# A change to a kernel

A Trainium2 kernel in raw Bass. Each change is traced through the code before it is run; then its result is given, and at the end why.

## The inputs

From the reference program:

~~~python
kernel_name = 'mk_decoder_postln_d1_seqx_r8_5a9664'
~~~

The reference program's inputs, by name, type and shape:

~~~text
x: float32 [64, 64, 128]
ctx_1024: float32 [64, 64, 128]
L0_attn_mask: bool [4, 256]
L0_attn_W_qk: float32 [128, 1024]
L0_attn_W_v: float32 [128, 128]
L0_attn_W_out: float32 [128, 128]
L0_attn_b_out: float32 [128]
L0_attn_conv: float32 [8, 21]
L0_xattn_w_igate: float32 [4, 384]
L0_xattn_b_igate: float32 [4]
L0_xattn_w_fgate: float32 [4, 384]
L0_xattn_b_fgate: float32 [4]
L0_xattn_ln_weight: float32 [128]
L0_ffn_shared_up: float32 [1, 128, 512]
L0_ffn_shared_down: float32 [1, 512, 128]
L0_ffn_routed_up: float32 [8, 128, 512]
L0_ffn_routed_down: float32 [8, 512, 128]
L0_ffn_router_w: float32 [128, 8]
~~~

## The kernel

This version passes the check below. Parts that the changes do not touch are left out, as marked.

~~~python
import concourse.bass as bass
from concourse import mybir
from contextlib import ExitStack
F32 = mybir.dt.float32
F32R = mybir.dt.float32r
BF16 = mybir.dt.bfloat16
I32 = mybir.dt.int32
ALU = mybir.AluOpType
ACT = mybir.ActivationFunctionType
AX = mybir.AxisListType
P = 128
B, S, D = 64, 64, 128
NT = B * S // P
GT = 4
NG = NT // GT
W = GT * P
H, DQ = 8, 64
DV = D // H
MAXPOS = 10
NH, DH = 4, 32
FF, E = 512, 8
FC = FF // P
FILL_TILES = 2 * NT + E
SLOT_TILES = FILL_TILES - 1
EARLY = 24
IN_LOOP = 56
LATE = SLOT_TILES - EARLY
ROW = D + 2
GATE, DEST = D, D + 1
DUMP = 9
REG = B * S + P
NR = NG // 2
RT = 2 * GT
# ... lines 34 to 39 stand in the diff
    def __call__(self, ins):
        self.n += 1
        ins.then_inc(self.sem, 1)
        self.eng.wait_ge(self.sem, self.base + self.n)
    def start(self, base):
        self.base, self.n = base, 0
def pause(eng, sem, value, passed):
    eng.wait_ge(sem, value)
    eng.sem_inc(passed, 1)
def spread(ap, shape):
    return ap.unsqueeze(len(shape) - 1).broadcast_to(shape)
def decoder_layer(nc, x, ctx_in, w_qk, w_v, w_out, b_out, conv, w_ig, b_ig, w_fg, b_fg, ln_w,
                  sh_up, sh_down, ro_up, ro_down, router_w, out):
    es = ExitStack()
    def sb(name, shape, dt=F32):
        return es.enter_context(nc.sbuf_tensor(name, shape, dt))
    def sem(name):
        return es.enter_context(nc.semaphore(name))
    pair = es.enter_context(nc.psum_tensor("pair", [P, 2, 512], F32))
    bank = [pair[:, n, :] for n in range(2)]
    bank += [es.enter_context(nc.psum_tensor(f"bank{n}", [P, 512], F32)) for n in range(2, 8)]
# ... lines 61 to 68 left out
    x2T = sb("x2T", [P, NT * P])
    wup = sb("wup", [P, E * FF])
    wdn = sb("wdn", [P, E * FC * D])
    sup = sb("sup", [P, FF])
    sdn = sb("sdn", [P, FC, D])
    ident = sb("ident", [P, P])
    identb = sb("identb", [P, P], BF16)
    onesb = sb("onesb", [P, P], BF16)
    trib = sb("trib", [P, P], BF16)
# ... lines 78 to 84 left out
    xT_hi = [sb(f"xT_hi{n}", [P, W], F32R) for n in range(2)]
    xT_lo = [sb(f"xT_lo{n}", [P, W], F32R) for n in range(2)]
# ... lines 87 to 96 left out
    rw = sb("rw", [P, E])
    flip = sb("flip", [S, P])
    xT = sb("xT", [P, W])
    zbuf = sb("zbuf", [P, max(H * W, NT * ROW)])
    z = [a[:, 0:H * W].rearrange("p (h w) -> p h w", h=H) for a in (zbuf, wup)]
# ... lines 102 to 118 left out
    x1T = sb("x1T", [P, W])
    hankel = probT[0:S, :].rearrange("p (h s) -> p h s", h=H)
    xTp = [xT, x1T]
    cT = [sb(f"cT{n}", [P, W]) for n in range(2)]
# ... lines 123 to 156 left out
    lg = sb("lg", [P, RT, E])
    m8 = sb("m8", [P, RT])
    cand = sb("cand", [P, RT, E])
    hot = sb("hot", [P, 2, RT, E])
    hotb = sb("hotb", [P, RT, E], BF16)
    psum_e = sb("psum_e", [P, RT])
    p2nd = sb("p2nd", [P, RT])
# ... lines 164 to 168 left out
    rk = sb("rk", [P, 2, RT, E])
    ext = sb("ext", [P, E, RT + 1])
    cume = sb("cume", [P, E, RT + 1])
    segm = sb("segm", [P, E, RT + 1])
    sl = sb("sl", [P, RT, E])
    sel = sb("sel", [P, 2, RT, E])
    slotf = sb("slotf", [P, 2, RT])
# ... lines 176 to 193 left out
    prefill = x2T[:, 0:DUMP * ROW].rearrange("p (b r) -> p b r", r=ROW)
    shT = [qblk[a][:, :, :, :].rearrange("p n h s -> p (n h s)").rearrange("p (c w) -> p c w", w=W) for a in range(2)]
# ... lines 196 to 203 left out
    y0, y1, fin = (a[:, :].rearrange("p (t d) -> p t d", d=D) for a in (wup, wdn, x2T))
    names = """ld_tok ld_tok1 ld_wqk ld_conv ld_hank hank_ps bias_ok qzero_ok ld_attn ld_small ld_gw ld_wup ld_wdn ld_sh st_cpad cpad_ok
    const_p const_v wq_ok read_ok gwT_ps gw_ok vsteps xT_ps xT_ok xhi_ok xlo_ok
    wqlo_ok z_ps z_ok s_ps v_ps v_ok logit_ok exp_ok pT_ps pT_ok av_ps o_ok oT_ps oT_ok pr_ps
    res_ok stat_ok mv_ok lnv_ok rstd_ok x1_ok asteps cs_ok x1T_ps x1T_ok cT_ps cT_ok g_ps
    vc_ps nrm_ok nsq_ok fabs_ok fexp_ok flog_ok igsteps al_ok rh_ok mrow_ok emx_ok floor_ok qblk_ok
    vals_ok dd_ps decay_ok c_ok u_ps h_ok hsq_ok hva_ok hn_ok hln_ok hrs_ok res1_ok mv1_ok lnv1_ok
    rstd1_ok x2_ok bsteps x2T_ps lg_ps lg_ok lmax_ok lexp_ok tokb_ok lnd_ok fl_ps hlw_ok
    tk_ok x2e_ok shift_ok rsteps hotb_ok rank_ps rk_ok slot_ok cnt_ok toff_ok st_pad iota_ok
    pre_ok shu_ps sh_ok shd_ps shk_ps base_ok xr_ps xrT_ok up_ps wst_ok hT_ok y_ps y_ok passed_pool
    passed_dve passed_act passed_pe mv2_ok lnv2_ok rstd2_ok fina_ok find_ok tot_ps st_fin st_out""".split()
    s = {n: sem(n) for n in names}
    ld_xr = [sem(f"ld_xr{n}") for n in range(NX)]
    sc_y = [sem(f"sc_y{n}") for n in range(4)]
    ld_y = [sem(f"ld_y{n}") for n in range(NG)]
    scat = [sem(f"scat{n}") for n in range(NR)]
    def g4(t):
        return bass.ds(t, GT)
    SH_BANK = [0, 1, 7, 3]
    FIN_BANK = [4, 5, 0, 1, 2, 3, 6, 7]
    A_TILES = [(3, g + 1) for g in range(NG - 3)] + [(4, NG - 2), (0, NG - 2), (4, NG - 1)]
    D_TILES = [(1, g + 1) for g in range(NG - 3)] + [(0, NG - 3), (4, NG - 2), (0, NG - 2)]
    def total(t):
        g, k = t // GT, t % GT
        return bank[FIN_BANK[g]][:, k * D:(k + 1) * D]
    def x_bank(g):
        return bank[4 if g == 0 else 0]
    def c_bank(g):
        return bank[5 if g == 0 else 1]
    block = es.enter_context(nc.Block())
    @block.sync
    def _(sp):
        def load_x(g):
            r = slice(g * GT, g * GT + GT)
            if g > 1:
                sp.wait_ge(s["ld_tok"], 16 * (g - 1))
            sp.dma_start(tok[:, r, :], x_tok[:, r, :]).then_inc(s["ld_tok1" if g == 1 else "ld_tok"], 16)
        sp.dma_start(cin[:, :], conv).then_inc(s["ld_conv"], 16)
        load_x(0)
        sp.dma_start(wqk, w_qk).then_inc(s["ld_wqk"], 16)
        load_x(1)
        sp.dma_start(gw[0:NH, :], w_ig).then_inc(s["ld_gw"], 16)
        sp.dma_start(gw[NH:2 * NH, :], w_fg).then_inc(s["ld_gw"], 16)
        for dst, src in ((bi[:, :], bass.AP(tensor=b_ig.tensor, offset=0, ap=[[0, P // NH], [1, NH], [1, 1]])),
                         (bf[:, :], bass.AP(tensor=b_fg.tensor, offset=0, ap=[[0, P // NH], [1, NH], [1, 1]])),
                         (rw[:, :], router_w),
                         (lnw[:, :], bass.AP(tensor=ln_w.tensor, offset=0, ap=[[0, P], [1, D]]))):
            sp.dma_start(dst, src).then_inc(s["ld_small"], 16)
        sp.wait_ge(s["cpad_ok"], 3)
        sp.dma_start(conv_pad, cpad[:, :]).then_inc(s["st_cpad"], 16)
        sp.wait_ge(s["st_cpad"], 16)
# ... lines 255 to 263 left out
        sp.dma_start(wdn[:, :].rearrange("p (e c h) -> p e c h", e=E, c=FC),
# ... lines 265 to 292 left out
        for b in range(NR // 2):
            sp.wait_ge(scat[b], 16 * 2 * RT)
# ... lines 295 to 303 left out
        for b in range(NR // 2, NR):
            sp.wait_ge(scat[b], 16 * 2 * RT)
# ... lines 306 to 325 left out
    def _(pool):
# ... lines 327 to 339 left out
        st(pool.memset(ident[:, :], 0.0))
        st(pool.affine_select(out=ident[:, :], in_=ident[:, :], compare_op=ALU.not_equal, fill=1.0,
                              base=0, pattern=[[-1, P]], channel_multiplier=1))
        st(pool.tensor_copy(identb[:, :], ident[:, :]))
        st(pool.memset(flip[:, :], 0.0))
        st(pool.affine_select(out=flip[:, :].rearrange("p (a s) -> p a s", a=2), in_=flip[:, :].rearrange("p (a s) -> p a s", a=2),
                              compare_op=ALU.not_equal, fill=1.0, base=1 - S, pattern=[[0, 2], [1, S]], channel_multiplier=1))
        st(pool.memset(causal[:, :], 0.0))
        for a in range(2):
            v = causal[a * S:(a + 1) * S, :].rearrange("p (h s) -> p h s", h=NH)
            st(pool.affine_select(out=v, in_=v, compare_op=ALU.is_ge, fill=-BIG, base=0,
                                  pattern=[[0, NH], [1, S]], channel_multiplier=-1))
        st(pool.memset(trib[:, :], 1.0))
        st(pool.affine_select(out=trib[:, :], in_=trib[:, :], compare_op=ALU.is_gt, fill=0.0, base=0,
                              pattern=[[1, P]], channel_multiplier=-1))
        st(pool.memset(cen[:, :], -1.0 / DH))
        for h in range(NH):
            v = cen[:, h * DH:(h + 1) * DH]
            st(pool.affine_select(out=v, in_=v, compare_op=ALU.is_ge, fill=0.0, base=-h * DH, pattern=[[0, DH]], channel_multiplier=1))
            st(pool.affine_select(out=v, in_=v, compare_op=ALU.is_ge, fill=0.0, base=(h + 1) * DH - 1, pattern=[[0, DH]], channel_multiplier=-1))
        st(pool.tensor_tensor(cen[:, :], cen[:, :], ident[:, :], ALU.add))
        st(pool.iota(io_e[:, :], [[-1, E]], base=E, channel_multiplier=0, allow_small_or_imprecise_dtypes=True))
        st(pool.iota(io_128[:, :], [[P, NT]], base=0, channel_multiplier=0, allow_small_or_imprecise_dtypes=True))
        st(pool.iota(io_reg[:, :], [[REG, E]], base=0, channel_multiplier=0, allow_small_or_imprecise_dtypes=True))
        st(pool.iota(io_full[:, :], [[P, NT]], base=P - 1, channel_multiplier=0, allow_small_or_imprecise_dtypes=True))
        st(pool.iota(io_tau[:, :], [[1, LATE]], base=0, channel_multiplier=0, allow_small_or_imprecise_dtypes=True))
        st(pool.iota(ext[:, :, 0], [[REG, E]], base=0, channel_multiplier=0, allow_small_or_imprecise_dtypes=True))
        st(pool.iota(tkr[:, :, :].bitcast(I32)[:, :, DEST], [[1, NT]], base=0, channel_multiplier=NT))
# ... lines 368 to 371 left out
        pool.iota(prefill[:, :, :].bitcast(I32)[:, :, DEST], [[P, DUMP]], base=2 * B * S,
# ... lines 373 to 386 left out
        def scatter(n):
            t, k = n // 2, n % 2
            g = t // GT
            if n % (2 * GT) == 0:
                pool.wait_ge(s["slot_ok"], g // 2 + 1)
                pool.wait_ge(s["tk_ok"], 16 * (g + 1))
            pool.indirect_dma_start(slots, bass.IndirectOffsetOnAxis(ap=slot[:, k, t:t + 1], axis=0),
                                    (tkr, tk1)[k][:, t, :], None).then_inc(scat[g // 2], 16)
        def in_group(g):
            first = 2 * GT * (g - 5)
            pool.wait_ge(s["dd_ps"], GT * g + 1)
            scatter(first)
            pool.wait_ge(s["dd_ps"], GT * g + 2)
            scatter(first + 1)
            pool.wait_ge(s["dd_ps"], GT * g + 3)
            scatter(first + 2)
            pool.wait_ge(s["u_ps"], GT * g + 1)
            scatter(first + 3)
            pool.wait_ge(s["dd_ps"], GT * g + 4)
            scatter(first + 4)
            pool.wait_ge(s["u_ps"], GT * g + 2)
            scatter(first + 5)
            pool.wait_ge(s["lg_ps"], g - 1)
            scatter(first + 6)
            pool.wait_ge(s["u_ps"], GT * g + 4)
            scatter(first + 7)
        def in_shared(g):
            first = 2 * GT * 3 + 2 + 4 * (g - 1)
            pool.wait_ge(s["shu_ps"], FC * g + 2)
            scatter(first)
            pool.wait_ge(s["shu_ps"], FC * g + FC)
            scatter(first + 1)
            pool.wait_ge(s["shk_ps"], 3 * (g - 1) + 2)
            scatter(first + 2)
            pool.wait_ge(s["shd_ps"], g)
            scatter(first + 3)
        pool.wait_ge(s["s_ps"], NT)
        pool.iota(tk1[:, :, :].bitcast(I32)[:, :, DEST], [[1, NT]], base=B * S, channel_multiplier=NT).then_inc(s["iota_ok"], 1)
        pool.wait_ge(s["iota_ok"], 1)
        for g in range(1, NG + 1):
# ... lines 427 to 437 stand in the diff
        pool.wait_ge(s["shd_ps"], NG)
        scatter(IN_LOOP - 1)
        def rows_out(t, n):
            pause(pool, s["y_ok"], t + 1, s["passed_pool"])
            pool.indirect_dma_start(routed, bass.IndirectOffsetOnAxis(ap=xr[n][:, :].bitcast(I32)[:, DEST:DEST + 1], axis=0),
                                    yr[n % 4][:, :], None).then_inc(sc_y[n % 4], 16)
        for t in range(2 * NX):
            rows_out(t, t % NX)
            if t % 2 == 0 and IN_LOOP + t // 2 < 2 * NT:
                scatter(IN_LOOP + t // 2)
        with pool.Fori(2, SLOT_TILES // NX) as i:
            for n in range(NX):
                rows_out(NX * i + n, n)
        for n in range(SLOT_TILES % NX):
            rows_out(SLOT_TILES - SLOT_TILES % NX + n, n)
    @block.scalar
    def _(act):
        def x_hi(g, q):
            act.wait_ge(s["xT_ok"], g + 1)
            if not isinstance(g, int) or g >= 2:
# ... lines 458 to 479 left out
        def v_evac(g, first):
            act.wait_ge(s["v_ps"], g + 1)
            if not first:
# ... lines 483 to 515 left out
        def group_a(g, q, more, turn=True, first=False, front=False):
            if not first:
# ... lines 518 to 526 left out
            v_evac(g, first)
            pT_evac(g, 0)
            if not first:
# ... lines 530 to 536 left out
            if not first:
# ... lines 538 to 561 left out
        act.preload_act_table_set("natural_log_exp_and_others")
# ... lines 563 to 581 left out
        group_a(0, 0, True, first=True)
# ... lines 583 to 594 left out
        def x2_keep(g):
            act.wait_ge(s["x2T_ps"], g + 1)
            act.activation(x2T[:, g * W:(g + 1) * W], bank[2][:, :], ACT.Copy).then_inc(s["x2e_ok"], 1)
        def probabilities(r):
            act.wait_ge(s["lmax_ok"], r + 1)
            act.activation(lg[:, :, :], lg[:, :, :], ACT.Exp).then_inc(s["lexp_ok"], 1)
# ... lines 601 to 615 left out
        def squares(g):
            for j in range(2):
                act.activation(hsq[:, 8 * j:8 * j + 8, :], heads_of(j), ACT.Square).then_inc(s["hsq_ok"], 1)
# ... lines 619 to 625 left out
        def rsqrt_x(g):
            rsqrt(s["mv1_ok"], GT * g + GT, mv[:, :, 1], lnv[:, :], s["lnv1_ok"], rstd[:, :], s["rstd1_ok"], g + 1)
        def group_b(g):
            now, before, last = 0 <= g < NG, 0 <= g - 1 < NG, 0 <= g - 2 < NG
            after, second = 0 <= g + 1 < NG, 0 <= g + 2 < NG
            if now:
                floors(g)
            if before:
                heads_keep(g - 1)
            if now:
                decays(g, 0)
            if before:
                squares(g - 1)
            if last:
                rsqrt_x(g - 2)
            if now:
                decays(g, 1)
            if after:
                queries(g + 1, 0)
                queries(g + 1, 1)
                gates(g + 1)
                values(g + 1)
            if before:
# ... lines 649 to 654 stand in the diff
            if now:
                decays(g, 3)
            if last:
                x2_keep(g - 2)
            if after:
                maxima(g + 1)
# ... lines 661 to 666 stand in the diff
            if second:
                turned_x(g + 2)
        def x2_high(g):
            if g >= 2:
# ... lines 671 to 676 stand in the diff
        act.wait_ge(s["ld_sh"], 32)
        act.activation(sup_hi[:, :], sup[:, :], ACT.Copy).then_inc(s["xhi_ok"], 1)
        for g in range(1, NG):
# ... lines 680 to 705 stand in the diff
        def gelu(t, n):
            act.wait_ge(s["up_ps"], t + 1)
            act.activation(hT[:, n % 2, :], bank[2 + n % 2][:, :], ACT.Gelu).then_inc(s["hT_ok"], 1)
        with act.Fori(0, SLOT_TILES // 2) as i:
            for n in range(2):
                gelu(2 * i + n, n)
        if SLOT_TILES % 2:
            gelu(SLOT_TILES - 1, 0)
        act.preload_act_table_set("natural_log_exp_and_others")
        def last_rstd(g):
            r = slice(g * GT, g * GT + GT)
            act.wait_ge(s["mv2_ok"], GT * g + GT)
            act.activation(lnf[:, r], mvf[:, r, 1], ACT.Ln, bias=eps[:, 0:1]).then_inc(s["lnv2_ok"], 1)
            act.wait_ge(s["lnv2_ok"], g + 1)
            act.activation(rstdf[:, r], lnf[:, r], ACT.Exp, scale=-0.5).then_inc(s["rstd2_ok"], 1)
        def last_act(g):
            act.wait_ge(s["shift_ok"], min(g + 1, NG - 1))
            for t in range(g * GT, g * GT + A_TILES[g][0]):
                m = act.activation(fin[:, t, :], total(t), ACT.Identity, scale=rstdf[:, t:t + 1], bias=shift[:, t:t + 1])
            m.then_inc(s["fina_ok"], 1)
        last_rstd(0)
# ... lines 727 to 732 left out
    def _(pe):
        mm = pe.matmul
        def warm(n):
            for _ in range(n):
                mm(bank[4][:, 0:P], ident[:, :], ident[:, :], start=True, stop=True)
        def filler(b, n):
            for _ in range(n):
                mm(bank[b][:, 0:P], ident[:, :], ident[:, :], start=True, stop=True)
        def x_turn(g):
# ... lines 742 to 749 left out
            for k in range(GT):
                m = pe.transpose(bank[7][:, k * P:(k + 1) * P], tok[:, g * GT + k, :], ident[:, :])
            m.then_inc(s["xT_ps"], 1)
        def z_mm(g, h):
# ... lines 754 to 758 left out
            mm(bank[4 + h % 2][:, :], wq_hi[:, h, :], xh[:, :], start=True, stop=False)
            mm(bank[4 + h % 2][:, :], wq_lo[:, h, :], xh[:, :], start=False, stop=False)
            mm(bank[4 + h % 2][:, :], wq_hi[:, h, :], xl[:, :], start=False, stop=True).then_inc(s["z_ps"], 1)
        def proj(g, k):
            pe.wait_ge(s["oT_ok"], GT * g + k + 1)
            mm(bank[2 + k % 2][:, 264:264 + D], oT[:, :], wo[:, :], start=True, stop=True).then_inc(s["pr_ps"], 1)
        def out_turn(g, k):
            pe.wait_ge(s["o_ok"], GT * g + k + 1)
            pe.transpose(bank[2 + k % 2][:, 136:136 + P], o[:, :], ident[:, :]).then_inc(s["oT_ps"], 1)
        def scores(g, k):
# ... lines 769 to 773 left out
            for c in range(H // 2):
                for e in range(2):
                    for a in range(2):
                        r, t = slice(e * DQ, (e + 1) * DQ), slice(k * P + a * S, k * P + a * S + S)
                        m = mm(bank[e][a * S:(a + 1) * S, c * S:(c + 1) * S], zg[r, c, t], zg[r, H // 2 + c, t],
                               start=True, stop=True)
            m.then_inc(s["s_ps"], 1)
        def values(g):
            pe.wait_ge(s["xT_ok"], min(g + 2, NG))
            for k in range(GT):
                for a in range(2):
                    for half in range(2):
                        m = mm(bank[7][half * S:(half + 1) * S, k * P + a * 64:k * P + a * 64 + 64],
# ... lines 787 to 790 left out
        def prob_turn(g, k):
            pe.wait_ge(s["exp_ok"], GT * g + k + 1)
            pe.wait_ge(s["pT_ok"], GT * g + k + 1)
            for j in range(4):
                m = pe.transpose(bank[6][:, j * P:(j + 1) * P], prob[:, k, j * P:(j + 1) * P], ident[:, :])
            m.then_inc(s["pT_ps"], 1)
        def heads(g, k):
# ... lines 798 to 801 left out
            for j in range(4):
                for a in range(2):
                    m = mm(bank[2 + k % 2][a * S:(a + 1) * S, j * 34:j * 34 + 34],
# ... lines 805 to 807 left out
        def group_a(g):
            more, first, last = g + 1 < NG, g == 0, g == NG - 1
            scores(g, 0)
            if not first:
# ... lines 812 to 818 left out
            if not first:
# ... lines 820 to 823 left out
            if not first:
# ... lines 825 to 828 left out
            if not first:
# ... lines 830 to 836 left out
            if not first:
# ... lines 838 to 865 left out
        def turn_ctx(g):
# ... lines 867 to 869 left out
            for k in range(GT):
                m = pe.transpose(c_bank(g)[:, k * P:(k + 1) * P], cs[:, k, :], ident[:, :])
            m.then_inc(s["cT_ps"], 1)
        def turn_x(g):
# ... lines 874 to 876 left out
            for k in range(GT):
                m = pe.transpose(x_bank(g)[:, k * P:(k + 1) * P], tok[:, g * GT + k, :], ident[:, :])
            m.then_inc(s["x1T_ps"], 1)
        def centred(g):
            for k in range(GT):
                m = mm(c_bank(g)[:, k * P:(k + 1) * P], cT[g % 2][:, k * P:(k + 1) * P], cen[:, :], start=True, stop=True)
            m.then_inc(s["vc_ps"], 1)
        def gates(g):
# ... lines 885 to 888 left out
            for ty in range(2):
                for n, src in enumerate((xTp[g % 2], cT[g % 2])):
                    for k in range(GT):
                        m = mm(bank[7][k * HR:(k + 1) * HR, ty * P:(ty + 1) * P], wg[n][:, ty, :], src[:, k * P:(k + 1) * P],
# ... lines 893 to 899 left out
        for c in range(3):
            m = pe.transpose(bank[6][:, 8 * c:8 * c + 8], gw[:, c * D:(c + 1) * D], ident[0:8, 0:8])
        m.then_inc(s["gwT_ps"], 1)
        for h in range(H):
# ... lines 904 to 908 left out
            if h == 5:
                pe.wait_ge(s["const_p"], 5)
                pe.wait_ge(s["ld_hank"], 16)
                mm(bank[2][:, :], flip[:, :], hankel.rearrange("p h s -> p (h s)"), start=True, stop=True).then_inc(s["hank_ps"], 1)
# ... lines 913 to 931 left out
        def floors(g):
            pause(pe, s["emx_ok"], g + 1, s["passed_pe"])
            pe.transpose(bank[7][:, 2 * P:3 * P], emx[:, :], ident[:, :]).then_inc(s["fl_ps"], 1)
        def qk(g, k):
# ... lines 936 to 943 left out
            for a in range(2):
                mm(bk[a * S:(a + 1) * S, 0:256], cT[q][:, k * P + a * S:k * P + a * S + S],
                   qblk[q][:, 2 * k + a, :, :], start=True, stop=True)
            r = slice(k * HR, (k + 1) * HR)
            for a in range(2):
                mm(bk[a * S:(a + 1) * S, 256:512], al[q][r, a * S:(a + 1) * S], rh[q][r, a, :, :],
                   start=True, stop=False, skip_group_check=True)
            mm(bk[:, 256:512], identb[:, :], causal[:, :], start=False, stop=True,
               skip_group_check=True).then_inc(s["dd_ps"], 1)
        def av(g, k):
            q = g % 2
            if k == 0:
                pe.wait_ge(s["vals_ok"], g + 1)
            if g > 0 and k % 2 == 0:
                pe.wait_ge(s["hsq_ok"], 2 * g - 1 + k // 2)
            pause(pe, s["c_ok"], GT * g + k + 1, s["passed_pe"])
            for h in range(NH):
                for a in range(2):
                    r = slice(a * S, (a + 1) * S)
                    c = (k % 2) * 132 + h * 33
                    m = mm(bank[5 + k // 2][r, c:c + 33], cmat[r, k % 2, h * S:(h + 1) * S],
                           vals[q][r, k, h, :], start=True, stop=True)
            m.then_inc(s["u_ps"], 1)
        def x2_turn(g):
            pe.wait_ge(s["x2_ok"], GT * g + GT)
            if g > 0:
                pe.wait_ge(s["lg_ok"], g)
            if g >= 2:
                pe.wait_ge(s["rk_ok"], min(g // 2, NR - 2) if g < NG - 2 else (g + 1) // 2 - 1)
            for k in range(GT):
                m = pe.transpose(bank[2][:, k * P:(k + 1) * P], tok[:, g * GT + k, :], ident[:, :])
            m.then_inc(s["x2T_ps"], 1)
# ... lines 976 to 986 stand in the diff
        def sh_up_mm(g, chunks=range(FC)):
            for c in chunks:
                if g >= 1:
                    pe.wait_ge(s["sh_ok"], FC * (g - 1) + c + 1)
                if c == 0:
                    pe.wait_ge(s["xlo_ok"], NG + 2 + g)
                u, f = bank[SH_BANK[c]][:, :], slice(c * P, (c + 1) * P)
                mm(u, sup_hi[:, f], x2_hi[g % 2], start=True, stop=False)
                mm(u, sup_lo[:, f], x2_hi[g % 2], start=False, stop=False)
                mm(u, sup_hi[:, f], x2_lo[g % 2], start=False, stop=True).then_inc(s["shu_ps"], 1)
        def group_b(g):
            now, last = 0 <= g < NG, 0 <= g - 2 < NG
            after, second = 0 <= g + 1 < NG, 0 <= g + 2 < NG
            if now:
                floors(g)
                qk(g, 0)
                qk(g, 1)
            if after:
                gates(g + 1)
            if g >= 4 and g % 2 == 0:
                ranks((g - 4) // 2)
            if after:
                centred(g + 1)
            if g == NG - 1:
                pe.wait_ge(s["vals_ok"], NG)
                sh_up_mm(0, [1])
# ... lines 1013 to 1019 left out
            if g == NG - 1:
                pe.wait_ge(s["floor_ok"], NG)
                sh_up_mm(0, [2])
# ... lines 1023 to 1027 left out
            if g == NG - 2:
                pe.wait_ge(s["ld_sh"], 32)
                pe.wait_ge(s["xlo_ok"], NG + 1)
                pe.wait_ge(s["qblk_ok"], NH * NG)
                sh_up_mm(0, [0])
            if g == NG - 1:
                pe.wait_ge(s["c_ok"], NT - 1)
                sh_up_mm(0, [3])
            if last:
                router(g - 2)
            if second:
                turn_x(g + 2)
            if now:
                av(g, 3)
        pe.wait_ge(s["res_ok"], NT + GT)
        for g in range(NG):
            group_b(g)
        def sh_down_mm(g):
            pe.wait_ge(s["sh_ok"], FC * g + FC)
            if g >= 2:
                pe.wait_ge(s["base_ok"], g - 1)
            for k in range(GT):
                for c in range(FC):
# ... lines 1051 to 1076 stand in the diff
            return pe.value_load(texpi[0:1, bass.ds(t, 1)], min_val=0, max_val=E - 1)
        def turn(t, n, i):
            pe.wait_ge(ld_xr[n % NX], 16 * (i + 1))
            if not (isinstance(t, int) and t < 2):
                pe.wait_ge(s["xrT_ok"], t - 1)
            pe.transpose(bank[n % 2][:, 0:P], xr[n % NX][:, 0:D], ident[:, :]).then_inc(s["xr_ps"], 1)
        def up(t, n):
            pe.wait_ge(s["wst_ok"], t + 1)
            pe.wait_ge(s["xrT_ok"], t + 1)
            if not (isinstance(t, int) and t < 2):
                pe.wait_ge(s["hT_ok"], t - 1)
            for c in range(FC):
                m = mm(bank[2 + n % 2][:, c * P:(c + 1) * P], wst[:, n % 2, c * P:(c + 1) * P], xrT[:, n % 2, :],
                       start=True, stop=True)
            m.then_inc(s["up_ps"], 1)
        def down(t, n):
            e = expert(t)
            pe.wait_ge(s["hT_ok"], t + 1)
            if not (isinstance(t, int) and t < 2):
                pe.wait_ge(s["y_ok"], t - 1)
            for c in range(FC):
                m = mm(bank[6 + n % 2][:, 0:D], hT[:, n % 2, c * P:(c + 1) * P],
                       wdn[:, bass.ds(e * (FC * D) + c * D, D)], start=(c == 0), stop=(c == FC - 1))
# ... lines 1100 to 1107 left out
        def base_in(g):
# ... lines 1109 to 1116 left out
            mm(bank[FIN_BANK[g]][:, :], ident[:, :], tok[:, g * GT:g * GT + GT, :], start=True, stop=False, skip_group_check=True)
        def sums(g):
            r = slice(g * GT, g * GT + GT)
            pe.wait_ge(ld_y[g], 32)
            mm(bank[FIN_BANK[g]][:, :], ident[:, :], y0[:, r, :], start=False, stop=False, skip_group_check=True)
            mm(bank[FIN_BANK[g]][:, :], ident[:, :], y1[:, r, :], start=False, stop=True, skip_group_check=True).then_inc(s["tot_ps"], 1)
        pe.wait_ge(s["sh_ok"], FC * NG)
        sh_down_mm(NG - 1)
# ... lines 1125 to 1145 left out
    def _(dve):
# ... lines 1147 to 1157 left out
        st(dve.memset(onesb[:, :], 1.0))
# ... lines 1159 to 1189 left out
        st(dve.tensor_reduce(row[:, :], ident[:, :].rearrange("p (k r) -> p r k", k=GT)[:, 0:2 * NH, :], AX.X, ALU.add))
# ... lines 1191 to 1246 left out
        def group_a(g, first=False, last=False):
            ast.start(0 if first else g * A_STEPS - 1)
            scores(g, 0, ast)
            if not first:
# ... lines 1251 to 1254 left out
            if not first:
# ... lines 1256 to 1258 left out
            if not first:
# ... lines 1260 to 1266 left out
            assert ast.n == A_STEPS - (1 if first else 0)
        group_a(0, first=True)
# ... lines 1269 to 1276 left out
        dve.wait_ge(s["const_p"], N_CONST)
        bst = Steps(dve, s["bsteps"])
        def score(g, k):
            t = GT * g + k
            dve.wait_ge(s["decay_ok"], t + 1)
            if t >= 2:
                dve.wait_ge(s["u_ps"], t - 1)
            stt(cmat[:, k % 2, :], bank[3 + k % 2][:, 0:256], DH ** -0.5, decay[:, k % 2, :],
                ALU.mult, ALU.mult).then_inc(s["c_ok"], 1)
        def normaliser(g):
            dve.wait_ge(s["u_ps"], GT * g + GT)
            dve.wait_ge(s["floor_ok"], g + 1)
            for j in range(2):
                u = bank[5 + j][:, 0:264].rearrange("p (n d) -> p n d", d=DH + 1)
                m = dve.tensor_reduce(nrm[:, 2 * j:2 * j + 2, :].rearrange("p k h -> p (k h)"), u[:, :, DH:DH + 1], AX.X, ALU.max,
                                      apply_absolute_value=True)
                if j == 1:
                    bst(m)
            stt(nrm[:, :, :], floor[g % 2][:, :, :], 1e11, nrm[:, :, :], ALU.min, ALU.max).then_inc(s["nrm_ok"], 1)
        def logits_out(g):
# ... lines 1297 to 1303 stand in the diff
            dve.wait_ge(s["nsq_ok"], g + 1)
            stt(hva[:, :], hva[:, :], 1.0 / DH, nsq[:, :], ALU.mult, ALU.add).then_inc(s["hva_ok"], 1)
        def residual_b(g):
            dve.wait_ge(s["hrs_ok"], g + 1)
            dve.wait_ge(s["hlw_ok"], g + 1)
            tt(hlw[:, :, :], hlw[:, :, :], spread(hrs[:, :], [P, GT * NH, DH]), ALU.mult).then_inc(s["hn_ok"], 1)
            dve.wait_ge(s["hn_ok"], g + 1)
            h3 = hlw[:, :, :].rearrange("p (k h) d -> p k (h d)", k=GT)
            tt(res[:, :, :], h3, tok[:, g4(g * GT), :], ALU.add).then_inc(s["res1_ok"], 1)
            dve.wait_ge(s["res1_ok"], g + 1)
        def moments_b(g):
            for k in range(GT):
                m = dve.bn_stats(stats[:, k, :], res[:, k, :])
            m.then_inc(s["lnd_ok"], 1)
            pause(dve, s["lnd_ok"], g + 1, s["passed_dve"])
            for k in range(GT):
                dve.bn_aggr(mv[:, k, :], stats[:, k, :]).then_inc(s["mv1_ok"], 1)
        def x2_out(g):
            layernorm(g, s["mv1_ok"], s["rstd1_ok"], res, tok[:, g * GT:g * GT + GT, :], s["x2_ok"])
        r = Steps(dve, s["rsteps"])
        full = [P, RT, E]
        first_expert = io_e[:, :].unsqueeze(1).broadcast_to(full)
        def route_logits(b):
            dve.wait_ge(s["lg_ok"], 2 * b + 2)
            r(dve.tensor_reduce(m8[:, :], lg[:, :, :], AX.X, ALU.max))
            tt(lg[:, :, :], lg[:, :, :], spread(m8[:, :], full), ALU.subtract).then_inc(s["lmax_ok"], 1)
        def route_choice(b):
            dve.wait_ge(s["lexp_ok"], b + 1)
            if b > 0:
                dve.wait_ge(s["rank_ps"], b)
                dve.wait_ge(s["slot_ok"], b)
            r(stt(cand[:, :, :], lg[:, :, :], 1.0, first_expert, ALU.is_equal, ALU.mult))
            r(dve.tensor_reduce(m8[:, :], cand[:, :, :], AX.X, ALU.max))
            r(tt(hot[:, 0, :, :], cand[:, :, :], spread(m8[:, :], full), ALU.is_equal))
            r(dve.tensor_reduce(psum_e[:, :], lg[:, :, :], AX.X, ALU.add))
            r(stt(lg[:, :, :], hot[:, 0, :, :], -2.0, lg[:, :, :], ALU.mult, ALU.add))
            r(dve.tensor_reduce(p2nd[:, :], lg[:, :, :], AX.X, ALU.max))
            r(tt(cand[:, :, :], lg[:, :, :], spread(p2nd[:, :], full), ALU.is_equal))
            r(tt(cand[:, :, :], cand[:, :, :], first_expert, ALU.mult))
            r(dve.tensor_reduce(m8[:, :], cand[:, :, :], AX.X, ALU.max))
            r(tt(hot[:, 1, :, :], cand[:, :, :], spread(m8[:, :], full), ALU.is_equal))
            tt(hotb[:, :, :], hot[:, 0, :, :], hot[:, 1, :, :], ALU.add).then_inc(s["hotb_ok"], 1)
            c = slice(b * RT, b * RT + RT)
            r(dve.reciprocal(tkr[:, c, GATE], psum_e[:, :]))
            r(tt(tk1[:, c, GATE], p2nd[:, :], tkr[:, c, GATE], ALU.mult))
        def rank_out(b):
            dve.wait_ge(s["rank_ps"], b + 1)
            dve.tensor_copy(rk[:, :, :, :].rearrange("p k t e -> p (k t e)"), bank[2][:, 0:2 * RT * E]).then_inc(s["rk_ok"], 1)
        def route_slots(b):
            dve.wait_ge(s["rk_ok"], b + 1)
            fl = lambda a: a[:, :, :].rearrange("p e t -> p (e t)")
            r(dve.tensor_copy(ext[:, :, 1:RT + 1], rk[:, 1, :, :].rearrange("p t e -> p e t")))
            r(dve.tensor_tensor_scan(fl(cume), fl(segm), fl(ext), 0.0, ALU.mult, ALU.add))
            r(dve.tensor_copy(ext[:, :, 0], cume[:, :, RT]))
            r(tt(sl[:, :, :], rk[:, 0, :, :], cume[:, :, 0:RT].rearrange("p e t -> p t e"), ALU.add))
            r(tt(sel[:, :, :, :], sl[:, :, :].unsqueeze(1).broadcast_to([P, 2, RT, E]), hot[:, :, :, :], ALU.mult))
            r(dve.tensor_reduce(slotf[:, :, :], sel[:, :, :, :], AX.X, ALU.add))
            dve.tensor_copy(slot[:, :, b * RT:b * RT + RT], slotf[:, :, :]).then_inc(s["slot_ok"], 1)
        def tiles_of(rows, edge):
            r(tt(cnt[:, :], rows, io_reg[:, :], ALU.subtract))
            r(tt(gt[:, :, :], spread(cnt[:, :], [1, E, NT]), edge[:, :].unsqueeze(1).broadcast_to([1, E, NT]), ALU.is_gt))
            r(dve.tensor_reduce(ntile[:, :], gt[:, :, :], AX.X, ALU.add))
        def table(lo, n, tau):
            tiles, to = [1, n, E], slice(lo, lo + n)
            r(tt(tcmp[:, 0:n, :], ctile[:, :].unsqueeze(1).broadcast_to(tiles), spread(io_tau[:, 0:n], tiles), ALU.is_le))
            r(dve.tensor_reduce(texp[:, 0:n], tcmp[:, 0:n, :], AX.X, ALU.add))
            r(tsc(texp[:, 0:n], texp[:, 0:n], float(E - 1), None, ALU.min))
            r(dve.tensor_copy(texpi[:, to], texp[:, 0:n]))
            r(tt(tcmp[:, 0:n, :], tcmp[:, 0:n, :], skip[:, :].unsqueeze(1).broadcast_to(tiles), ALU.mult))
            r(dve.tensor_reduce(toff[:, 0:n], tcmp[:, 0:n, :], AX.X, ALU.add))
            r(stt(toff[:, 0:n], tau[:, 0:n], float(P), toff[:, 0:n], ALU.mult, ALU.add))
            dve.tensor_copy(toffi[:, to], toff[:, 0:n]).then_inc(s["toff_ok"], 1)
        def half_counts():
            dve.wait_ge(s["slot_ok"], NR // 2)
            r(dve.tensor_copy(half[:, :], cume[0:1, :, RT]))
# ... lines 1379 to 1389 left out
        def late_table():
            dve.wait_ge(s["slot_ok"], NR)
            last = cume[0:1, :, RT]
# ... lines 1393 to 1400 left out
        def base(g):
            dve.wait_ge(s["shd_ps"], g + 1)
            dve.wait_ge(scat[g // 2], 16 * 2 * RT)
            dve.wait_ge(s["tk_ok"], 16 * (g + 1))
            tg = tok[:, g * GT:g * GT + GT, :]
            stt(tg, tg, 2.0, bank[4 + g % 2][:, :].rearrange("p (k d) -> p k d", k=GT),
                ALU.mult, ALU.add).then_inc(s["base_ok"], 1)
        def group_b(g):
            now, before, last, after = 0 <= g < NG, 0 <= g - 1 < NG, 0 <= g - 2 < NG, 0 <= g + 1 < NG
            placed, chosen = g >= 4 and g % 2 == 0, g >= 3 and g % 2 == 1
            if now:
                score(g, 0)
            if before:
                variance(g - 1)
            if last:
                x2_out(g - 2)
            if placed:
                rank_out((g - 4) // 2)
            if now:
                score(g, 1)
            if after:
                front(g + 1)
            if now:
                score(g, 2)
            if before:
                residual_b(g - 1)
            if now:
# ... lines 1428 to 1444 stand in the diff
                    half_counts()
        def x2_low(g):
            dve.wait_ge(s["xhi_ok"], NG + 2 + g)
            if g >= 2:
                dve.wait_ge(s["shu_ps"], FC * (g - 1))
            tt(x2_lo[g % 2], x2T[:, g * W:(g + 1) * W], x2_hi[g % 2], ALU.subtract).then_inc(s["xlo_ok"], 1)
        dve.wait_ge(s["const_p"], N_TABLES)
        for g in range(NG):
            group_b(g)
            if g == 2:
                dve.wait_ge(s["xhi_ok"], NG + 1)
# ... lines 1456 to 1486 stand in the diff
            dve.wait_ge(s["xr_ps"], t + 1)
            dve.tensor_copy(xrT[:, n % 2, :], bank[n % 2][:, 0:P]).then_inc(s["xrT_ok"], 1)
        def w_out(t, n):
            e = dve.value_load(texpi[0:1, bass.ds(t, 1)], min_val=0, max_val=E - 1)
            if not (isinstance(t, int) and t < 2):
                pause(dve, s["up_ps"], t - 1, s["passed_dve"])
            dve.tensor_copy(wst[:, n % 2, :], wup[:, bass.ds(e * FF, FF)]).then_inc(s["wst_ok"], 1)
        def y_out(t, n, times):
            dve.wait_ge(s["y_ps"], t + 1)
            if not (isinstance(t, int) and t < 4):
                dve.wait_ge(sc_y[n % 4], 16 * times)
            tsc(yr[n % 4][:, :], bank[6 + n % 2][:, 0:D], xr[n % NX][:, GATE:GATE + 1], None,
                ALU.mult).then_inc(s["y_ok"], 1)
        def step(t, n, i):
            known = isinstance(t, int)
            if not known or 2 <= t < SLOT_TILES:
                w_out(t, n)
                x_out(t, n)
            if not known or (t >= 2 and t - 2 < SLOT_TILES):
                y_out(t - 2, n - 2, (t - 2) // 4 if known else 2 * i + (n - 2) // 4)
# ... lines 1507 to 1517 left out
        base(NG - 2)
        base(NG - 1)
# ... lines 1520 to 1575 left out
~~~

## The check

Each version is built for the chip and then run in the instruction-level simulator with its race detector on. The run must end, and the outputs must be finite and agree with the reference within bounds. A version can fail by a data race, a semaphore race, a deadlock, NaN or inf, wrong values, a read of memory that it has not written, or a refusal by the build. The simulator fills memory that was never written with NaN and refuses most reads of bytes that still belong to an earlier tile. The race detector takes semaphore waits and drains, with what follows from them, as order. Queue order serves between TensorE's matmuls and transposes, except in the row-tile case below; on another engine it does not order a compute instruction's write after an earlier compute instruction's read, whatever the distance. It also counts as data races, when nothing orders them, two engines on one PSUM bank and 32-partition quadrant, reads included; two matmuls from different row tiles of one tiling mode into one bank and quadrant; and two Pool instructions in which different Q7 cores both read or both write the same 16 partitions, the cores being counted from each operand's start partition. A wait on an engine's compute instruction covers its earlier compute instructions. Most reads of SBUF or PSUM bytes last written under another tensor's name are refused, padding included.

## Change 1, to the kernel above

~~~diff
--- before.py
+++ after.py
@@ -34,6 +34,7 @@
 BIG = 1e30
 LN_EPS = 1e-5
 N_CONST, N_TABLES = 20, 27
+LOGITS = 2 * RT * E
 class Steps:
     def __init__(self, eng, sem):
         self.eng, self.sem, self.base, self.n = eng, sem, 0, 0
@@ -427,11 +428,20 @@
             weighted(g - 1)
             if 5 <= g < NG:
                 in_group(g)
+        first = 2 * GT * 3
+        pool.wait_ge(s["shu_ps"], FC + 2)
+        scatter(first)
         pool.wait_ge(s["x2T_ps"], NG - 1)
-        scatter(2 * GT * 3)
+        scatter(first + 1)
+        pool.wait_ge(s["shu_ps"], FC + FC)
+        scatter(first + 2)
+        pool.wait_ge(s["shk_ps"], 2)
+        scatter(first + 3)
+        pool.wait_ge(s["shd_ps"], 1)
+        scatter(first + 4)
         pool.wait_ge(s["lg_ps"], NG - 1)
-        scatter(2 * GT * 3 + 1)
-        for g in range(1, NG):
+        scatter(first + 5)
+        for g in range(2, NG):
             in_shared(g)
         pool.wait_ge(s["shk_ps"], 3 * (NG - 1) + 2)
         scatter(IN_LOOP - 2)
@@ -649,6 +659,9 @@
                 rsqrt_h(g - 1)
             if now:
                 decays(g, 2)
+            if g == NG - 1:
+                shared_gelu(0, [0, 1])
+                act.preload_act_table_set("natural_log_exp_and_others")
             if after:
                 queries(g + 1, 2)
                 queries(g + 1, 3)
@@ -661,6 +674,7 @@
             if second:
                 turned_ctx(g + 2)
             if g == NG - 1:
+                x2_high(2)
                 rsqrt_x(g - 1)
             if g >= 3 and g % 2 == 1:
                 probabilities((g - 3) // 2)
@@ -671,6 +685,10 @@
                 act.wait_ge(s["shu_ps"], FC * (g - 1))
             act.wait_ge(s["x2e_ok"], g + 1)
             act.activation(x2_hi[g % 2], x2T[:, g * W:(g + 1) * W], ACT.Copy).then_inc(s["xhi_ok"], 1)
+        def shared_gelu(g, chunks=range(FC)):
+            for c in chunks:
+                act.wait_ge(s["shu_ps"], FC * g + c + 1)
+                act.activation(shT[g % 2][:, c, :], bank[SH_BANK[c]][:, :], ACT.Gelu).then_inc(s["sh_ok"], 1)
         act.wait_ge(s["st_out"], 16 * (FILL_TILES // DUMP))
         turned_x(1)
         group_b(0)
@@ -680,26 +698,25 @@
             group_b(g)
             if g == NG - 3:
                 x2_high(0)
-            if g == NG - 1:
+            if g == NG - 2:
                 x2_high(1)
+        shared_gelu(0, [2, 3])
         heads_keep(NG - 1)
         squares(NG - 1)
+        x2_keep(NG - 2)
+        shared_gelu(1)
+        act.preload_act_table_set("natural_log_exp_and_others")
         rsqrt_h(NG - 1)
-        def shared_gelu(g):
-            for c in range(FC):
-                act.wait_ge(s["shu_ps"], FC * g + c + 1)
-                act.activation(shT[g % 2][:, c, :], bank[SH_BANK[c]][:, :], ACT.Gelu).then_inc(s["sh_ok"], 1)
-        x2_keep(NG - 2)
-        shared_gelu(0)
-        x2_high(2)
-        shared_gelu(1)
-        rsqrt_x(NG - 1)
         x2_high(3)
-        x2_keep(NG - 1)
         shared_gelu(2)
         x2_high(4)
+        act.preload_act_table_set("natural_log_exp_and_others")
+        rsqrt_x(NG - 1)
+        shared_gelu(3)
+        x2_keep(NG - 1)
+        x2_high(5)
         probabilities(NR - 1)
-        for g in range(3, NG):
+        for g in range(4, NG):
             shared_gelu(g)
             if g + 2 < NG:
                 x2_high(g + 2)
@@ -976,11 +993,11 @@
         def router(g):
             pe.wait_ge(s["x2e_ok"], g + 1)
             for k in range(GT):
-                m = mm(bank[2][:, k * E:(k + 1) * E], x2T[:, g * W + k * P:g * W + (k + 1) * P], rw[:, :], start=True, stop=True)
+                m = mm(bank[2][:, LOGITS + k * E:LOGITS + (k + 1) * E], x2T[:, g * W + k * P:g * W + (k + 1) * P], rw[:, :], start=True, stop=True)
             m.then_inc(s["lg_ps"], 1)
         def ranks(r):
             pe.wait_ge(s["hotb_ok"], r + 1)
-            pe.wait_ge(s["lg_ok"], 2 * r + 2 if r != NR - 2 else NG - 1)
+            pe.wait_ge(s["x2e_ok"], NG - 1 if r == NR - 2 else 2 * r + 2)
             hb = hotb[:, :, :].rearrange("p t e -> p (t e)")
             mm(bank[2][:, 0:RT * E], trib[:, :], hb, start=True, stop=True)
             mm(bank[2][:, RT * E:2 * RT * E], onesb[:, :], hb, start=True, stop=True).then_inc(s["rank_ps"], 1)
@@ -1051,26 +1068,24 @@
                     m = mm(bank[4 + g % 2][:, k * D:(k + 1) * D], shT[g % 2][:, c, k * P:(k + 1) * P], sdn[:, c, :],
                            start=(c == 0), stop=(c == FC - 1))
                 m.then_inc(s["shk_ps"] if k < GT - 1 else s["shd_ps"], 1)
-        def hot_pe(n):
-            for _ in range(n):
-                mm(bank[4][:, 0:P], ident[:, :], ident[:, :], start=True, stop=True)
         pe.wait_ge(s["c_ok"], NT)
-        hot_pe(8)
+        sh_up_mm(1, [0, 1])
         x2_turn(NG - 2)
-        hot_pe(12)
+        sh_up_mm(1, [2, 3])
+        sh_down_mm(0)
+        ranks(NR - 2)
         router(NG - 2)
-        sh_up_mm(1)
-        ranks(NR - 2)
+        sh_up_mm(2)
         pe.wait_ge(s["hsq_ok"], 2 * NG)
-        sh_down_mm(0)
-        sh_up_mm(2)
+        sh_down_mm(1)
+        sh_up_mm(3)
         x2_turn(NG - 1)
-        sh_down_mm(1)
+        sh_down_mm(2)
         router(NG - 1)
-        sh_up_mm(3)
-        sh_down_mm(2)
+        sh_up_mm(4)
+        sh_down_mm(3)
         ranks(NR - 1)
-        for g in range(4, NG):
+        for g in range(5, NG):
             sh_up_mm(g)
             sh_down_mm(g - 1)
         def expert(t):
@@ -1297,7 +1312,7 @@
             if g >= 2 and g % 2 == 0:
                 dve.wait_ge(s["hotb_ok"], g // 2)
             pause(dve, s["lg_ps"], g + 1, s["passed_dve"])
-            dve.tensor_copy(lg[:, (g % 2) * GT:(g % 2) * GT + GT, :], bank[2][:, 0:GT * E].rearrange("p (k e) -> p k e", k=GT)).then_inc(s["lg_ok"], 1)
+            dve.tensor_copy(lg[:, (g % 2) * GT:(g % 2) * GT + GT, :], bank[2][:, LOGITS:LOGITS + GT * E].rearrange("p (k e) -> p k e", k=GT)).then_inc(s["lg_ok"], 1)
         def variance(g):
             dve.wait_ge(s["hsq_ok"], 2 * g + 2)
             bst(dve.tensor_reduce(hva[:, :], hsq[:, :, :], AX.X, ALU.add))
@@ -1428,17 +1443,20 @@
                 score(g, 3)
             if before:
                 moments_b(g - 1)
+            if g == NG - 1:
+                x2_low(2)
             if last:
                 logits_out(g - 2)
             if chosen:
                 route_logits((g - 3) // 2)
+            if g == NG - 1:
+                x2_out(g - 1)
             if now:
                 normaliser(g)
-            if g == NG - 1:
-                x2_out(g - 1)
-                variance(g)
             if chosen:
                 route_choice((g - 3) // 2)
+            if g == NG - 1:
+                variance(g)
             if placed:
                 route_slots((g - 4) // 2)
                 if (g - 4) // 2 == NR // 2 - 1:
@@ -1456,31 +1474,30 @@
                 tt(sup_lo[:, :], sup[:, :], sup_hi[:, :], ALU.subtract).then_inc(s["xlo_ok"], 1)
             if g == NG - 3:
                 x2_low(0)
-            if g == NG - 1:
+            if g == NG - 2:
                 x2_low(1)
+        rank_out(NR - 2)
         logits_out(NG - 2)
+        route_slots(NR - 2)
         residual_b(NG - 1)
+        x2_low(3)
         moments_b(NG - 1)
-        x2_low(2)
-        rank_out(NR - 2)
-        route_slots(NR - 2)
+        base(0)
         x2_out(NG - 1)
-        base(0)
+        base(1)
+        x2_low(4)
         logits_out(NG - 1)
         route_logits(NR - 1)
-        x2_low(3)
-        base(1)
+        x2_low(5)
+        base(2)
         route_choice(NR - 1)
-        x2_low(4)
-        base(2)
         rank_out(NR - 1)
-        x2_low(5)
+        x2_low(6)
+        base(3)
         route_slots(NR - 1)
-        base(3)
-        x2_low(6)
         early_table()
+        x2_low(7)
         base(4)
-        x2_low(7)
         late_table()
         base(5)
         def x_out(t, n):
~~~

### Trace

1. Hunks in order.
- Constants: `LOGITS = 2 * RT * E` = 128.
- Pool: n = 24..29 scattered by hand, then `in_shared` from g = 2.
- ACT group_b(7): `shared_gelu(0, [0, 1])` into shT[0] and `x2_high(2)` added. `shared_gelu` moves above the calls.
- ACT tail: `x2_high(1)` moves to g = 6; gelus, `x2_keep` and `rsqrt_x` reordered, table preloads added.
- PE: `router` writes bank 2 columns 128:160. `ranks` waits `x2e_ok` instead of `lg_ok`.
- PE tail: `hot_pe` removed, `ranks(2)` put before `router(6)`, sh_up and sh_down advanced.
- DVE: `logits_out` reads columns 128:160. Group 7 and the tail are reordered.

2. Names and sizes. RT = 8 and E = 8 stand before LOGITS. Columns 128:160 fit the 512-column bank, and `router` writes 4·8 = 32 columns, exactly what `logits_out` reads. The ranks write 0:128. `shared_gelu` is a closure defined before the first `group_b` call on ACT. All hold.

3. Pool counts. in_group ends at 8·(7-5)+7 = 23. By hand come 24..29, and in_shared(2) has first = 24+2+4 = 30. in_shared(7) has first = 50 and ends at 53; then 54 and 55. Nothing is skipped. n = 24 waits slot_ok 2; n = 32 waits slot_ok 3, given by route_slots(2).

4. shT reuse. Does a gelu overwrite data PE still reads? gelu(0) chunk 0 on ACT follows `decays(7,2)`; qblk[0] was last used by group 6, and `shu_ps` 2 comes from group_b(7) on PE, past group 6's queue, whose matmuls complete in program order. gelu(2) waits shu_ps 9, from sh_up(2), issued after sh_down(0). gelu(3) waits 13, after sh_down(1). gelu(4) waits 17, after sh_down(2). Closed.

5. xhi and xlo counts. x2_high(0), (1), (2) bring xhi_ok to 10, 11, 12; x2_low(2) waits 8+2+2 = 12 and shu_ps 4. x2_high(2) waits the same shu_ps 4, reached after chunk 3 of group 0, which waits c_ok 31; that needs score(7,2), ahead of x2_low(2) in DVE order. sh_up(1) waits xlo_ok 11, from the x2_low(1) moved to g = 6. The declarations of x2_hi and x2_lo are left out, so any alias of theirs is undecided.

6. Can the tail deadlock? PE: sh_up(1) needs sh_ok 1..4, which ACT gives before heads_keep(7). x2_turn(6) needs x2_ok 28, from x2_out(6) in group 7; lg_ok 6 and rk_ok 2 are earlier. ranks(2) needs hotb_ok 3 (route_choice(2) in group 7) and x2e_ok 7 (x2_keep(6), before shared_gelu(1)). variance(7) on DVE needs hsq_ok 16, from squares(7), ahead of that x2_keep. rank_out(2) then gets rank_ps 3. residual_b(7) needs rsqrt_h(7), behind gelu(1), which sh_up(1) feeds. x2_low(3) needs x2_high(3), next on ACT.

7. Later part. x2_out(7) needs rsqrt_x(7), after gelu(2) with shu_ps 12 from sh_up(2). sh_down(2) needs base_ok 1, from base(0), which needs shd_ps 1. router(7) needs x2_keep(7), behind gelu(3) with shu_ps 16 from sh_up(3), already issued. base(2) needs scat[1] = 256, that is n up to 31, released by shu_ps 12. base(4) needs n up to 47, released by shu_ps 28 from sh_up(6); sh_down(4) ahead of it waits base_ok 3 from base(2). No cycle in the printed lines.

8. `ranks` without `lg_ok`. Could ranks(0) meet logits_out(1) in bank 2? It waits hotb_ok 1; that increment follows route_logits(0), which waited `lg_ok` 2. ranks(1): hotb_ok 2 follows lg_ok 4, and router(4) comes later on PE. ranks(3): hotb_ok 4 follows lg_ok 8. These are all closed. For ranks(2), hotb_ok 3 follows lg_ok 6 and router(6) has not yet run; x2e_ok 7 covers the ACT read of x2_turn(6).

9. What follows each `ranks` in bank 2? After ranks(0), the next bank-2 user is x2_turn(2), with rk_ok min(1, 2) = 1. After ranks(1), x2_turn(4) waits rk_ok 2. Both hold PE until rank_out has read.
After ranks(2) the new order is:
`ranks(NR - 2)`
`router(NG - 2)`
router(6) waits only `pe.wait_ge(s["x2e_ok"], g + 1)` = 7, already passed inside ranks(2). It then writes bank 2, columns 128:160, all 128 partitions.

10. The other side: `rank_out(NR - 2)` waits `s["rank_ps"]` 3, incremented by the second ranks matmul, and reads `bank[2][:, 0:2 * RT * E]` on VectorE. Its `rk_ok` 3 is first awaited on PE by x2_turn(7), well after router(6). Does another edge order the two? From the read to router(6): PE's waits in between are hotb_ok 3 and x2e_ok 7; the first precedes rank_out in DVE's own order, and the second comes from x2_keep(6), which waits x2T_ps 7 and depends on no rank_out. From router(6) to the read: rank_out does not wait lg_ps; the lg_ps 7 wait stands in logits_out(6), after it. The two are unordered.

11. Do the disjoint columns save it? The Trainium skill's PSUM page says a TensorE write and a VectorE read in one bank and quadrant collide even at disjoint columns, and that guarding must be by bank and quadrant. The check counts that as a data race. The old order had router(6) before ranks(2), with ranks(2) waiting lg_ok 7, and x2_turn(7) after it waiting rk_ok 3, so this pair never met.

12. Remaining bank places. sh_down(0) in bank 4 follows c_ok 32, so score(7,3) has read it. sh_down(1) in bank 5 keeps the hsq_ok 16 wait. x2_turn(7) waits lg_ok 7 and rk_ok 3. sh_up(1) chunks wait sh_ok of the previous group's same chunk. These hold.

13. Weighing: no deadlock or wrong count appears. The missing order between router(6)'s write and rank_out(2)'s read of bank 2 exists on every schedule, since no semaphore path joins them. The forecast is a data race as a PSUM bank conflict.

Verdict before the run: it fails with a data race (chance of passing: 6 in 100).

### Result

The version failed with a data race.

~~~text
PsumBankConflict: PSUM bank conflict (core 0): DVE READ(bank2) and the earlier PE WRITE(bank2) both use PSUM bank 2, partitions 0-31, and nothing orders them: the earlier instruction is PE instruction #2097 and engine DVE is only synchronized with PE instructions through #2093.
Prior Instruction I-5171 :  PE Matmult out=[dt.float32@bank2_set+152:[[512, 128], [1, 8]]] in=[dt.float32@rw_set:[[8, 128], [1, 8]], dt.float32@x2T_set+3456:[[4096, 128], [1, 128]]] start_tensor_calc=True stop_tensor_calc=True tile_size=(128, 128) tile_position=(0, 0)  update:S[lg_ps]++1
Current Instruction I-8089 : DVE TensorCopy wait:S[rank_ps]>=3 out=[dt.float32@rk_set:[[128, 128], [1, 128]]] in=[dt.float32@bank2_set:[[512, 128], [1, 128]]]  update:S[rk_ok]++1
~~~

## Trying a fix

Steps 9 to 11 found it. `lg_ps` and offset 152 = 128 + 24 name router(6), k = 3; `rank_ps` >= 3 names rank_out(2). PE #2097 lies past #2093. A `rk_ok` wait of 3 before router(6) must order the read first and keep ranks(2) early.

~~~diff
--- before.py
+++ after.py
@@ -1075,4 +1075,5 @@
         sh_down_mm(0)
         ranks(NR - 2)
+        pe.wait_ge(s["rk_ok"], NR - 1)
         router(NG - 2)
         sh_up_mm(2)
~~~

rank_out(2) gives the third `rk_ok` after its read, so router(6) starts behind it. rank_out(2) needs only ranks(2) and group 7, whose variance(7) needs squares(7) on ACT; none of these needs router(6), so no cycle arises. logits_out(6) still follows through `lg_ps` 7. The remaining risk is a hidden fault in left-out lines, such as an alias of x2_hi or x2_lo under the earlier x2_high calls. A pass is likely. Chance of passing: 80 in 100.

The patched version passed the check.

The run confirms that `pe.wait_ge(s["rk_ok"], NR - 1)` orders router(6) behind rank_out(2)'s read, without deadlock; the patched version was not run on a chip. The patch cures the fault and keeps the rest of the change. It gives up overlap: `sh_up_mm(2)`, behind router(6) in PE's queue, now waits for that read too. The alias that the forecast feared lies in left-out lines; the check reported no fault from it.

## Why change 1 failed

The deciding rule, in the check and on the Trainium skill's PSUM page, is one bank and quadrant, whatever the address. Before the change `router(6)` came first, `ranks(2)` waited for `lg_ok` 7, and the next bank 2 writer, `x2_turn(7)`, waited for `rk_ok` 3.

A chip would be harmed if the two overlap in time: that page measured TensorE writes against VectorE reads at disjoint columns of one bank and quadrant, with an error status and mostly wrong read data. This kernel was not run there.

The trace in hindsight. Steps 9 to 11 decided it, and the message names exactly that pair. The group follows from `x2T_set+3456`, which is 6·512 + 3·128; `lg_ps` and offset 152 alone, from which the try named it, give only `router` and k = 3.

Step 4 is false in part. It closes gelu(0) chunk 0 with "`shu_ps` 2 comes from group_b(7) on PE". Chunk 0 waits for FC·0 + 0 + 1 = 1, raised by `sh_up_mm(0, [0])` in group_b(6); 2 is chunk 1's wait. The wait for 1 is enough for PE's reads: chunk 0 of `shT[0]` is columns 0 to 511, the part of `qblk[0]` that `qk(6, 0)` reads, and `qk(6, 0)` is issued earlier in group_b(6).

Step 10 says too much with "depends on no rank_out". `x2_keep(6)` waits for `x2T_ps` 7 from `x2_turn(6)`, which waits for `rk_ok` 2, given by `rank_out(1)`. It does not depend on `rank_out(2)`, so the conclusion stands.

Step 9's account of `x2_turn(2)` and `x2_turn(4)` rests on call sites in left-out lines. The failing run alone does not settle the freedom from deadlock claimed in steps 6 and 7. The patched version ran to its end with one more wait on PE, which takes no wait away, so that run bears the claim out.

To carry over. When matmul groups that share a PSUM bank are reordered, check that every access by another engine to a bank and quadrant is ordered, before or after, against each TensorE write into that bank and quadrant. Giving the groups separate columns orders nothing.
